# Gated attention block with fused layer norms and sign-weight feed-forward

A Trainium2 kernel in raw Bass, and a series of changes to it. Each change is traced through the code, then its result is given.

The kernel handles four batches of four 128-row tiles; each compute engine runs an unrolled opening for batch 0, then a `Fori(0, B - 1)` loop whose `back(b)` finishes batch b while it starts batch b + 1, and last the rest of batch `B - 1`. TensorE does the projections, scores, transposes, attention and feed-forward products in eight PSUM buffers that serve several purposes in turn. Most matmul operands are split into a rounded high part and a remainder: ScalarE makes most high parts and the exponentials, VectorE makes most remainders, the maxima, most statistics and the combining steps, and GPSIMD makes `xt_lo`, `ctx_lo`, the powers and most of the final additions. The sync engine issues most loads and all stores. Counting semaphores order the engines, so each wait names the count that must have been reached on a semaphore such as `proj_lo`, `xt_hi_done` or `pt_lo_done`.

## The inputs

The reference program's inputs, by name, type and shape:

~~~text
x: float32 [4, 512, 512]
ctx_1024: float32 [4, 512, 256]
g_xattn: float32 [1]
g_ffn: float32 [1]
L0_xattn_Wq: float32 [128, 256]
L0_xattn_bq: float32 [128]
L0_xattn_Wk: float32 [128, 256]
L0_xattn_bk: float32 [128]
L0_ffn_weight: float32 [512, 512]
L0_ffn_gamma: float32 [512]
L0_ffn_beta: float32 [512]
L0_ffn_ln_weight: float32 [512]
L0_ffn_ln_bias: float32 [512]
~~~

## The kernel

This version passes the check below.

~~~python
import concourse.bass as bass
from concourse import mybir
from contextlib import ExitStack
def flamingo_block_kernel(nc, x, x_t, ctx_t, g_xattn, g_ffn, wq_t, bq, wk_t, bk,
                          weight_t, gamma, beta, ln_weight, ln_bias_t, out):
    f32 = mybir.dt.float32
    f32r = mybir.dt.float32r
    ALU = mybir.AluOpType
    ACT = mybir.ActivationFunctionType
    AX = mybir.AxisListType
    P = 128
    B, L, N = x.shape
    C = ctx_t.shape[1]
    D = wq_t.shape[1]
    T = L // P
    KN = N // P
    KC = C // P
    EPS = 1e-5
    WHOLE = 2
    WARM = 7
    HALF = T // 2
    es = ExitStack()
    with es:
        def sb(name, shape, dt=f32):
            return es.enter_context(nc.sbuf_tensor(name, shape, dt))
        def pb(name, shape):
            return es.enter_context(nc.psum_tensor(name, shape, f32))
        def sem(name):
            return es.enter_context(nc.semaphore(name))
        wq_sb = sb("wq_sb", [P, KC, D])
        wk_sb = sb("wk_sb", [P, KC, D])
        wq_hi = sb("wq_hi", [P, KC, D], f32r)
        wq_lo = sb("wq_lo", [P, KC, D], f32r)
        wk_hi = sb("wk_hi", [P, KC, D], f32r)
        wk_lo = sb("wk_lo", [P, KC, D], f32r)
        bqk = sb("bqk", [P, 2])
        w_raw = sb("w_raw", [P, KN, N])
        w_sign = sb("w_sign", [P, KN, N], f32r)
        ln_w = sb("ln_w", [P, N])
        gain = sb("gain", [P, N])
        shift = sb("shift", [P, N])
        shift_h = sb("shift_h", [P, N])
        lnb_col = sb("lnb_col", [P, KN])
        lnb_hi = sb("lnb_hi", [P, KN, P], f32r)
        lnb_lo = sb("lnb_lo", [P, KN, P], f32r)
        gates = sb("gates", [P, 2])
        tanh_g = sb("tanh_g", [P, 2])
        w_maxes = sb("w_maxes", [P, KN])
        w_max = sb("w_max", [P, 1])
        w_scale = sb("w_scale", [P, 1])
        ident = sb("ident", [P, P])
        table_in = sb("table_in", [P, T])
        neg_half = sb("neg_half", [P, T])
        ctx_sb = sb("ctx_sb", [P, B, KC, L])
        ctx_hi = sb("ctx_hi", [P, B - WHOLE, KC, L], f32r)
        ctx_lo = sb("ctx_lo", [P, B - WHOLE, KC, L], f32r)
        x_sb = sb("x_sb", [P, T, N])
        xt_raw = sb("xt_raw", [P, T, KN, P])
        xt_hi = sb("xt_hi", [P, T, KN, P], f32r)
        xt_lo = sb("xt_lo", [P, T, KN, P], f32r)
        q_hi = sb("q_hi", [P, L], f32r)
        q_lo = sb("q_lo", [P, L], f32r)
        q_hi_later = sb("q_hi_later", [P, B, L], f32r)
        q_lo_later = sb("q_lo_later", [P, B, L], f32r)
        k_hi = sb("k_hi", [P, B, L], f32r)
        k_lo = sb("k_lo", [P, B, L], f32r)
        neg_max = sb("neg_max", [P, T])
        row_sum = sb("row_sum", [P, T])
        row_inv = sb("row_inv", [P, T])
        prob = sb("prob", [P, T, L])
        pt_hi = sb("pt_hi", [P, KN, L], f32r)
        pt_lo = sb("pt_lo", [P, KN, L], f32r)
        st1 = sb("st1", [P, T, 6])
        mv1 = sb("mv1", [P, T, 2])
        unread = sb("unread", [P, 2, N])
        neg_mean1 = sb("neg_mean1", [P, T])
        sq_sum1 = sb("sq_sum1", [P, T])
        var1 = sb("var1", [P, T])
        rstd1 = sb("rstd1", [P, T])
        y_scale = sb("y_scale", [P, T])
        y_bias = sb("y_bias", [P, T])
        st2 = sb("st2", [P, T, 6])
        mv2 = sb("mv2", [P, T, 2])
        var2 = sb("var2", [P, T])
        rstd2 = sb("rstd2", [P, T])
        x1 = sb("x1", [P, T, N])
        zw = sb("zw", [P, T, N])
        zt_hi = sb("zt_hi", [P, 2, KN, P], f32r)
        zt_lo = sb("zt_lo", [P, 2, KN, P], f32r)
        ffn = sb("ffn", [P, 3, N])
        ps_score = [pb(f"ps_score{i}", [P, L]) for i in range(2)]
        ps_turn = [pb(f"ps_turn{i}", [P, L]) for i in range(2)]
        ps_y = [pb(f"ps_y{i}", [P, L]) for i in range(2)]
        ps_ffn = [pb(f"ps_ffn{i}", [P, N]) for i in range(2)]
        wq_in = sem("wq_in")
        wk_in = sem("wk_in")
        ctx_in = [[sem(f"ctx_in{b}_{k}") for k in range(KC)] for b in range(B)]
        bias_in = sem("bias_in")
        gates_in = sem("gates_in")
        w_in = [sem(f"w_in{k}") for k in range(KN)]
        rows_in = sem("rows_in")
        table_done = sem("table_done")
        x_in = [sem(f"x_in{t}") for t in range(T)]
        xt_in = [sem(f"xt_in{t}") for t in range(T)]
        out_stored = [sem(f"out_stored{t}") for t in range(T)]
        ident_done = sem("ident_done")
        tanh_done = sem("tanh_done")
        sign_done = sem("sign_done")
        wmax_done = sem("wmax_done")
        scale_done = sem("scale_done")
        half_done = sem("half_done")
        lnb_done = sem("lnb_done")
        gain_done = sem("gain_done")
        shift_done = sem("shift_done")
        w_hi_done = sem("w_hi_done")
        w_lo_done = sem("w_lo_done")
        ctx_hi_done = sem("ctx_hi_done")
        ctx_lo_done = sem("ctx_lo_done")
        proj_ready = sem("proj_ready")
        proj_hi = sem("proj_hi")
        proj_lo = sem("proj_lo")
        q_moved = sem("q_moved")
        score_ready = sem("score_ready")
        pt_ready = sem("pt_ready")
        pt_hi_done = sem("pt_hi_done")
        pt_lo_done = sem("pt_lo_done")
        zt_ready = sem("zt_ready")
        zt_hi_done = sem("zt_hi_done")
        zt_lo_done = sem("zt_lo_done")
        y_ready = sem("y_ready")
        ffn_ready = sem("ffn_ready")
        ffn_evac = sem("ffn_evac")
        max_done = sem("max_done")
        exp_done = sem("exp_done")
        inv_done = sem("inv_done")
        prob_done = sem("prob_done")
        xt_hi_done = sem("xt_hi_done")
        xt_lo_done = sem("xt_lo_done")
        mean1_done = sem("mean1_done")
        square1_done = sem("square1_done")
        var1_done = sem("var1_done")
        scale1_done = sem("scale1_done")
        x_biased = sem("x_biased")
        later_zeroed = sem("later_zeroed")
        rstd1_done = sem("rstd1_done")
        ln1_done = sem("ln1_done")
        x1_done = sem("x1_done")
        stat1 = sem("stat1")
        stat2 = sem("stat2")
        rstd2_done = sem("rstd2_done")
        zw_done = sem("zw_done")
        x1b_done = sem("x1b_done")
        out_done = sem("out_done")
        last_out_done = sem("last_out_done")
        last_stored = sem("last_stored")
        STAT2 = 2 * T + 2
        block = es.enter_context(nc.Block())
        score_first = (ps_score[0], ps_score[1], ps_turn[0], ps_turn[1])
        prob_first = (ps_score[0], ps_score[1], ps_ffn[0], ps_y[1])
        prob_later = (ps_score[0], ps_score[1], ps_y[0], ps_y[1])
        proj_bank = (ps_ffn, ps_y, ps_ffn, ps_turn)
        halves = (slice(0, N // 2), slice(N // 2, N))
        half_bank = (ps_ffn[T % 2], ps_score[0])
        def prob_bank(b, t):
            return (prob_first if isinstance(b, int) else prob_later)[t]
        def score_bank(b, t):
            return score_first[t] if isinstance(b, int) else ps_score[t % 2]
        @block.sync
        def _(sp):
            def load_ctx(b):
                for k in range(KC):
                    sp.dma_start(ctx_sb[:, b, k, :], ctx_t[b, k * P:(k + 1) * P, :]).then_inc(ctx_in[b][k], 16)
            def load_xt(b, t):
                sp.dma_start(xt_raw[:, t, :, :], x_t[b, t, :, :, :]).then_inc(xt_in[t], 16)
            def load_x(b, t):
                sp.dma_start(x_sb[:, t, :], x[b, t * P:(t + 1) * P, :]).then_inc(x_in[t], 16)
            def store(b, t):
                sp.wait_ge(out_done, T * b + t + 1)
                sp.dma_start(out[b, t * P:(t + 1) * P, :], x1[:, t, :]).then_inc(out_stored[t], 16)
            for t in range(T):
                sp.sem_inc(out_stored[t], 16)
            sp.dma_start(wq_sb[:, :, :], wq_t.rearrange("(k p) d -> p k d", p=P)).then_inc(wq_in, 16)
            load_ctx(0)
            sp.dma_start(wk_sb[:, :, :], wk_t.rearrange("(k p) d -> p k d", p=P)).then_inc(wk_in, 16)
            load_ctx(1)
            for t in range(T):
                load_x(0, t)
            for b in range(2, B):
                load_ctx(b)
            for t in range(T):
                load_xt(0, t)
            for k in range(KN):
                sp.dma_start(w_raw[:, k, :], weight_t[k * P:(k + 1) * P, :]).then_inc(w_in[k], 16)
            for row, dst in ((ln_weight, ln_w), (gamma, gain), (beta, shift)):
                sp.dma_start(dst[:, :], row.rearrange("(a n) -> a n", a=1).broadcast_to([P, N]))\
                  .then_inc(rows_in, 16)
            with sp.Fori(0, B - 1) as b:
                for t in range(T):
                    sp.wait_ge(x1_done, T * b + t + 1)
                    load_x(b + 1, t)
                    sp.wait_ge(xt_lo_done, T * b + t + 1)
                    load_xt(b + 1, t)
                for t in range(T):
                    store(b, t)
            for t in range(T - 2):
                store(B - 1, t)
            t = T - 1
            sp.wait_ge(last_out_done, 1)
            sp.dma_start(out[B - 1, (t - 1) * P:t * P, :], x1[:, t - 1, :]).then_inc(out_stored[t - 1], 16)
            for h, cols in enumerate(halves):
                sp.wait_ge(last_out_done, 2 + h)
                sp.dma_start(out[B - 1, t * P:(t + 1) * P, cols], x1[:, t, cols]).then_inc(last_stored, 16)
            sp.wait_ge(last_stored, 32)
            for t in range(T):
                sp.wait_ge(out_stored[t], 16 * (B + 1 if t < T - 1 else B))
        @block.tensor
        def _(pe):
            def project(b, j):
                if proj_bank[b] is ps_turn:
                    pe.wait_ge(exp_done, T)
                bank = proj_bank[b][j]
                if b < WHOLE:
                    for k in range(KC):
                        if j == 0:
                            pe.wait_ge(ctx_in[b][k], 16)
                        mm = pe.matmul(bank[:, :], (wq_sb, wk_sb)[j][:, k, :], ctx_sb[:, b, k, :],
                                       start=(k == 0), stop=(k == KC - 1))
                    mm.then_inc(proj_ready, 1)
                    return
                w_hi, w_lo = ((wq_hi, wq_lo), (wk_hi, wk_lo))[j]
                i = b - WHOLE
                pe.wait_ge(w_lo_done, 2)
                pe.wait_ge(ctx_hi_done, i + 1)
                for n, (lhs, rhs) in enumerate(((w_hi, ctx_hi), (w_lo, ctx_hi), (w_hi, ctx_lo))):
                    if n == 2:
                        pe.wait_ge(ctx_lo_done, i + 1)
                    for k in range(KC):
                        mm = pe.matmul(bank[:, :], lhs[:, k, :], rhs[:, i, k, :],
                                       start=(n == 0 and k == 0), stop=(n == 2 and k == KC - 1))
                mm.then_inc(proj_ready, 1)
            def scores(b, t):
                if isinstance(b, int):
                    if t == 0:
                        pe.wait_ge(proj_lo, 2)
                elif t == 0:
                    pe.wait_ge(q_moved, 2 * b)
                elif t >= 2:
                    pe.wait_ge(exp_done, T * b + t - 1)
                for i, (lhs, rhs) in enumerate(((q_hi, k_hi), (q_hi, k_lo), (q_lo, k_hi))):
                    mm = pe.matmul(score_bank(b, t)[:, :], lhs[:, t * P:(t + 1) * P], rhs[:, b, :],
                                   start=(i == 0), stop=(i == 2))
                mm.then_inc(score_ready, 1)
            def turn(bank, src, ready):
                for k in range(KN):
                    mm = pe.transpose(bank[:, k * P:(k + 1) * P], src[:, k * P:(k + 1) * P], ident[:, :])
                mm.then_inc(ready, 1)
            def turn_prob(b, t):
                pe.wait_ge(prob_done, T * b + t + 1)
                if isinstance(b, int):
                    if t >= 2:
                        pe.wait_ge(proj_lo, (5, 4)[t - 2])
                elif t < 2:
                    pe.wait_ge(exp_done, T * b + t + 3)
                else:
                    pe.wait_ge(x1_done, T * (b - 1) + t + 1)
                turn(prob_bank(b, t), prob[:, t, :], pt_ready)
            def turn_ffn(b, t):
                pe.wait_ge(zw_done, T * b + t + 1)
                turn(ps_turn[t % 2], zw[:, t, :], zt_ready)
            def attend(b, t):
                if t == 0:
                    pe.wait_ge(pt_hi_done, T * (b + 1))
                    if not isinstance(b, int):
                        pe.wait_ge(pt_lo_done, T * b + 3)
                pe.wait_ge(xt_lo_done, T * b + t + 1)
                if t >= 2:
                    pe.wait_ge(x1_done, T * b + t - 1)
                for i, (lhs, rhs) in enumerate(((xt_hi, pt_hi), (xt_lo, pt_hi), (xt_hi, pt_lo))):
                    if t == 0 and i == 2:
                        pe.wait_ge(pt_lo_done, T * (b + 1))
                    for k in range(KN):
                        mm = pe.matmul(ps_y[t % 2][:, :], lhs[:, t, k, :], rhs[:, k, :],
                                       start=(k == 0 and i == 0), stop=(k == KN - 1 and i == 2))
                mm.then_inc(y_ready, 1)
            def feed(b, t):
                pe.wait_ge(zt_hi_done, T * b + t + 1)
                pe.wait_ge(ffn_evac, T * b + max(t, 1))
                for i, lhs in enumerate((zt_hi, zt_lo)):
                    if i == 1:
                        pe.wait_ge(zt_lo_done, T * b + t + 1)
                    for k in range(KN):
                        mm = pe.matmul(ps_ffn[(t + 1) % 2][:, :], lhs[:, t % 2, k, :], w_sign[:, k, :],
                                       start=(k == 0 and i == 0), stop=(k == KN - 1 and i == 1))
                mm.then_inc(ffn_ready, 1)
            def back(b):
                scores(b + 1, 0)
                attend(b, 1)
                scores(b + 1, 1)
                turn_ffn(b, 0)
                attend(b, 2)
                turn_ffn(b, 1)
                scores(b + 1, 2)
                scores(b + 1, 3)
                feed(b, 0)
                attend(b, 3)
                turn_ffn(b, 2)
                turn_prob(b + 1, 0)
                turn_prob(b + 1, 1)
                turn_prob(b + 1, 2)
                feed(b, 1)
                turn_prob(b + 1, 3)
                feed(b, 2)
                turn_ffn(b, 3)
                attend(b + 1, 0)
                feed(b, 3)
            def last(b):
                attend(b, 1)
                turn_ffn(b, 0)
                attend(b, 2)
                turn_ffn(b, 1)
                attend(b, 3)
                feed(b, 0)
                turn_ffn(b, 2)
                feed(b, 1)
                turn_ffn(b, 3)
                feed(b, 2)
                t = T - 1
                pe.wait_ge(zt_lo_done, T * (b + 1))
                pe.wait_ge(ffn_evac, T * b + t)
                for h, cols in enumerate(halves):
                    for k in range(KN):
                        for i, lhs in enumerate((zt_hi, zt_lo)):
                            mm = pe.matmul(half_bank[h][:, cols], lhs[:, t % 2, k, :], w_sign[:, k, cols],
                                           start=(k == 0 and i == 0), stop=(k == KN - 1 and i == 1))
                    mm.then_inc(ffn_ready, 1)
            pe.wait_ge(later_zeroed, 2)
            for _ in range(WARM):
                pe.matmul(ps_score[0][:, :], q_hi_later[:, B - 1, :P], q_lo_later[:, B - 1, :],
                          start=True, stop=True)
            pe.wait_ge(wq_in, 16)
            project(0, 0)
            pe.wait_ge(wk_in, 16)
            project(0, 1)
            project(1, 0)
            for t in range(T):
                scores(0, t)
            project(1, 1)
            project(2, 0)
            project(2, 1)
            pe.wait_ge(ident_done, 2)
            turn_prob(0, 0)
            turn_prob(0, 1)
            project(3, 0)
            turn_prob(0, 2)
            turn_prob(0, 3)
            project(3, 1)
            attend(0, 0)
            pe.wait_ge(proj_lo, 2 * B)
            pe.wait_ge(sign_done, 1)
            pe.wait_ge(lnb_done, 2)
            for k in range(KN):
                for i, lhs in enumerate((lnb_hi, lnb_lo)):
                    mm = pe.matmul(ps_ffn[0][:, :], lhs[:, k, :], w_sign[:, k, :],
                                   start=(k == 0 and i == 0), stop=(k == KN - 1 and i == 1))
            mm.then_inc(ffn_ready, 1)
            with pe.Fori(0, B - 1) as b:
                back(b)
            last(B - 1)
        @block.scalar
        def _(act):
            act.wait_ge(half_done, 1)
            nc.scalar.activation(table_in[:, :], neg_half[:, :], ACT.Tanh).then_inc(table_done, 1)
            act.wait_ge(table_done, 1)
            act.dma_start(bqk[:, 0:1], bq.rearrange("(p a) -> p a", a=1)).then_inc(bias_in, 16)
            act.dma_start(bqk[:, 1:2], bk.rearrange("(p a) -> p a", a=1)).then_inc(bias_in, 16)
            act.dma_start(gates[:, 0:1], g_xattn.rearrange("(a n) -> a n", a=1).broadcast_to([P, 1]))\
               .then_inc(gates_in, 16)
            act.dma_start(gates[:, 1:2], g_ffn.rearrange("(a n) -> a n", a=1).broadcast_to([P, 1]))\
               .then_inc(gates_in, 16)
            act.dma_start(lnb_col[:, :], ln_bias_t[:, :]).then_inc(gates_in, 16)
            def round_qk(b, j):
                dst = ((q_hi[:, :] if b == 0 else q_hi_later[:, b - 1, :]), k_hi[:, b, :])[j]
                act.wait_ge(proj_ready, 2 * b + j + 1)
                nc.scalar.activation(dst, proj_bank[b][j][:, :], ACT.Identity,
                                     bias=bqk[:, j:j + 1]).then_inc(proj_hi, 1)
            def round_ctx(b):
                for k in range(KC):
                    act.wait_ge(ctx_in[b][k], 16)
                nc.scalar.activation(ctx_hi[:, b - WHOLE, :, :], ctx_sb[:, b, :, :], ACT.Copy)\
                         .then_inc(ctx_hi_done, 1)
            def exps(b, t):
                act.wait_ge(max_done, T * b + t + 1)
                nc.scalar.activation(prob[:, t, :], score_bank(b, t)[:, :], ACT.Exp,
                                     bias=neg_max[:, t:t + 1], accum_out=row_sum[:, t:t + 1])\
                         .then_inc(exp_done, 1)
            def normalise(b, t):
                act.wait_ge(inv_done, T * b + t + 1)
                nc.scalar.activation(prob[:, t, :], prob[:, t, :], ACT.Copy,
                                     scale=row_inv[:, t:t + 1]).then_inc(prob_done, 1)
            def split_xt(b, t):
                act.wait_ge(xt_in[t], 16 * (b + 1))
                act.wait_ge(y_ready, T * (b - 1) + t + 1)
                nc.scalar.activation(xt_hi[:, t, :, :], xt_raw[:, t, :, :], ACT.Copy)\
                         .then_inc(xt_hi_done, 1)
            def stats_x(b, t):
                act.wait_ge(x_in[t], 16 * (b + 1))
                nc.scalar.activation(unread[:, 0, :], x_sb[:, t, :], ACT.Copy, scale=-1.0 / N,
                                     accum_out=neg_mean1[:, t:t + 1]).then_inc(mean1_done, 1)
                act.wait_ge(mean1_done, HALF * (b - 1) + t + 1)
                if t > 0:
                    act.wait_ge(square1_done, HALF * (b - 1) + t)
                nc.scalar.activation(unread[:, 1, :], x_sb[:, t, :], ACT.Square, bias=neg_mean1[:, t:t + 1],
                                     accum_out=sq_sum1[:, t:t + 1]).then_inc(square1_done, 1)
            def bias_x(b):
                act.wait_ge(ln1_done, 2 * b + 1)
                for t in range(T):
                    nc.scalar.activation(x_sb[:, t, :], x_sb[:, t, :], ACT.Identity,
                                         bias=y_bias[:, t:t + 1]).then_inc(x_biased, 1)
            def turned_prob_hi(b, t):
                act.wait_ge(pt_ready, T * b + t + 1)
                nc.scalar.activation(pt_hi[:, :, t * P:(t + 1) * P],
                                     prob_bank(b, t)[:, :].rearrange("p (k m) -> p k m", k=KN), ACT.Copy)\
                         .then_inc(pt_hi_done, 1)
            def turned_ffn_hi(b, t):
                act.wait_ge(zt_ready, T * b + t + 1)
                nc.scalar.activation(zt_hi[:, t % 2, :, :],
                                     ps_turn[t % 2][:, :].rearrange("p (k m) -> p k m", k=KN), ACT.Copy)\
                         .then_inc(zt_hi_done, 1)
            def back(b):
                exps(b + 1, 0)
                normalise(b + 1, 0)
                exps(b + 1, 1)
                turned_ffn_hi(b, 0)
                normalise(b + 1, 1)
                turned_ffn_hi(b, 1)
                split_xt(b + 1, 0)
                stats_x(b + 1, 0)
                exps(b + 1, 2)
                exps(b + 1, 3)
                normalise(b + 1, 2)
                normalise(b + 1, 3)
                turned_ffn_hi(b, 2)
                turned_prob_hi(b + 1, 0)
                turned_prob_hi(b + 1, 1)
                turned_prob_hi(b + 1, 2)
                stats_x(b + 1, 1)
                turned_prob_hi(b + 1, 3)
                split_xt(b + 1, 1)
                turned_ffn_hi(b, 3)
                bias_x(b + 1)
                split_xt(b + 1, 2)
                split_xt(b + 1, 3)
            for arrived, w, hi in ((wq_in, wq_sb, wq_hi), (wk_in, wk_sb, wk_hi)):
                act.wait_ge(arrived, 16)
                nc.scalar.activation(hi[:, :, :], w[:, :, :], ACT.Copy).then_inc(w_hi_done, 1)
            act.wait_ge(bias_in, 16 * 2)
            round_qk(0, 0)
            act.wait_ge(gates_in, 16 * 3)
            nc.scalar.activation(tanh_g[:, :], gates[:, :], ACT.Tanh).then_inc(tanh_done, 1)
            round_qk(0, 1)
            nc.scalar.activation(lnb_hi[:, :, :], lnb_col[:, :].unsqueeze(2).broadcast_to([P, KN, P]),
                                 ACT.Copy).then_inc(lnb_done, 1)
            round_qk(1, 0)
            round_ctx(WHOLE)
            exps(0, 0)
            exps(0, 1)
            exps(0, 2)
            exps(0, 3)
            round_qk(1, 1)
            normalise(0, 0)
            normalise(0, 1)
            round_qk(2, 0)
            normalise(0, 2)
            normalise(0, 3)
            round_qk(2, 1)
            for t in range(T):
                turned_prob_hi(0, t)
            round_qk(3, 0)
            for k in range(KN):
                act.wait_ge(w_in[k], 16)
            nc.scalar.activation(w_sign[:, :, :], w_raw[:, :, :], ACT.Sign).then_inc(sign_done, 1)
            round_qk(3, 1)
            bias_x(0)
            act.wait_ge(xt_hi_done, HALF)
            for t in range(HALF, T):
                act.wait_ge(xt_in[t], 16)
                nc.scalar.activation(xt_hi[:, t, :, :], xt_raw[:, t, :, :], ACT.Copy).then_inc(xt_hi_done, 1)
            act.wait_ge(rows_in, 48)
            nc.scalar.activation(shift[:, :], shift[:, :], ACT.Copy, scale=tanh_g[:, 1:2])\
                     .then_inc(shift_done, 1)
            act.wait_ge(ffn_ready, 1)
            nc.scalar.activation(shift_h[:, :], ps_ffn[0][:, :], ACT.Copy).then_inc(ffn_evac, 1)
            with act.Fori(0, B - 1) as b:
                back(b)
            for t in range(T):
                turned_ffn_hi(B - 1, t)
        @block.vector
        def _(dve):
            def row_max(b, t):
                dve.wait_ge(score_ready, T * b + t + 1)
                nc.vector.tensor_reduce(neg_max[:, t:t + 1], score_bank(b, t)[:, :], AX.X, ALU.max,
                                        negate=True).then_inc(max_done, 1)
            def invert(b, t):
                dve.wait_ge(exp_done, T * b + t + 1)
                nc.vector.reciprocal(row_inv[:, t:t + 1], row_sum[:, t:t + 1]).then_inc(inv_done, 1)
            def rest_qk(b, j):
                dst = ((q_lo[:, :] if b == 0 else q_lo_later[:, b - 1, :]), k_lo[:, b, :])[j]
                hi = ((q_hi[:, :] if b == 0 else q_hi_later[:, b - 1, :]), k_hi[:, b, :])[j]
                dve.wait_ge(proj_hi, 2 * b + j + 1)
                nc.vector.scalar_tensor_tensor(out=dst, in0=proj_bank[b][j][:, :], scalar=bqk[:, j:j + 1],
                                               in1=hi.bitcast(f32), op0=ALU.add, op1=ALU.subtract)\
                         .then_inc(proj_lo, 1)
            def round_ctx(b):
                for k in range(KC):
                    dve.wait_ge(ctx_in[b][k], 16)
                nc.vector.tensor_copy(ctx_hi[:, b - WHOLE, :, :], ctx_sb[:, b, :, :]).then_inc(ctx_hi_done, 1)
            def stats_x(b, tiles):
                for t in tiles:
                    dve.wait_ge(x_in[t], 16 * (b + 1))
                    nc.vector.bn_stats(st1[:, t, :], x_sb[:, t, :]).then_inc(stat1, 1)
                dve.drain()
                for t in tiles:
                    nc.vector.bn_aggr(mv1[:, t, :], st1[:, t, :]).then_inc(stat1, 1)
            def move_q(b):
                nc.vector.tensor_copy(q_hi[:, :], q_hi_later[:, b, :]).then_inc(q_moved, 1)
                nc.vector.tensor_copy(q_lo[:, :], q_lo_later[:, b, :]).then_inc(q_moved, 1)
            def var_x(b):
                first = isinstance(b, int)
                cols = slice(0 if first else HALF, T)
                if not first:
                    dve.wait_ge(square1_done, HALF * b)
                    nc.vector.tensor_scalar(var1[:, :HALF], sq_sum1[:, :HALF], 1.0 / N, EPS,
                                            ALU.mult, ALU.add).then_inc(var1_done, 1)
                dve.wait_ge(stat1, 2 * T + 2 * HALF * b)
                nc.vector.tensor_scalar(var1[:, cols], mv1[:, cols, 1], EPS, None, ALU.add)\
                         .then_inc(var1_done, 1)
            def scale_x(b):
                first = isinstance(b, int)
                cols = slice(0 if first else HALF, T)
                dve.wait_ge(rstd1_done, b + 1)
                nc.vector.tensor_scalar(y_scale[:, :], rstd1[:, :], tanh_g[:, 0:1], None, ALU.mult)\
                         .then_inc(scale1_done, 1)
                dve.wait_ge(scale1_done, b + 1)
                if not first:
                    nc.vector.tensor_tensor(y_bias[:, :HALF], neg_mean1[:, :HALF], y_scale[:, :HALF],
                                            ALU.mult).then_inc(ln1_done, 1)
                nc.vector.scalar_tensor_tensor(out=y_bias[:, cols], in0=mv1[:, cols, 0], scalar=-1.0,
                                               in1=y_scale[:, cols], op0=ALU.mult, op1=ALU.mult)\
                         .then_inc(ln1_done, 1)
            def add_y(b, t):
                dve.wait_ge(out_stored[t], 16 * (b + 1))
                dve.wait_ge(x_biased, T * b + t + 1)
                dve.wait_ge(y_ready, T * b + t + 1)
                nc.vector.scalar_tensor_tensor(out=x1[:, t, :], in0=ps_y[t % 2][:, :],
                                               scalar=y_scale[:, t:t + 1], in1=x_sb[:, t, :],
                                               op0=ALU.mult, op1=ALU.add).then_inc(x1_done, 1)
            def mean_x1(b, t):
                dve.wait_ge(x1_done, T * b + t + 1)
                nc.vector.bn_stats(st2[:, t, :], x1[:, t, :]).then_inc(stat2, 1)
                dve.drain()
                nc.vector.bn_aggr(mv2[:, t, :], st2[:, t, :]).then_inc(stat2, 1)
            def centre(b, t):
                dve.wait_ge(stat2, STAT2 * b + 2 * t + 2 + t // HALF)
                nc.vector.scalar_tensor_tensor(out=zw[:, t, :], in0=x1[:, t, :], scalar=mv2[:, t, 0:1],
                                               in1=ln_w[:, :], op0=ALU.subtract, op1=ALU.mult)\
                         .then_inc(zw_done, 1)
            def var_both(b, half):
                cols = slice(half * HALF, (half + 1) * HALF)
                nc.vector.tensor_scalar(var2[:, cols], mv2[:, cols, 1], 1.0 + EPS, EPS * EPS,
                                        ALU.mult, ALU.add).then_inc(stat2, 1)
            def turned_prob_lo(b, t):
                dve.wait_ge(pt_hi_done, T * b + t + 1)
                cols = slice(t * P, (t + 1) * P)
                nc.vector.tensor_tensor(pt_lo[:, :, cols], prob_bank(b, t)[:, :].rearrange("p (k m) -> p k m", k=KN),
                                        pt_hi[:, :, cols].bitcast(f32), ALU.subtract).then_inc(pt_lo_done, 1)
            def turned_ffn_lo(b, t):
                dve.wait_ge(zt_hi_done, T * b + t + 1)
                nc.vector.tensor_tensor(zt_lo[:, t % 2, :, :],
                                        ps_turn[t % 2][:, :].rearrange("p (k m) -> p k m", k=KN),
                                        zt_hi[:, t % 2, :, :].bitcast(f32), ALU.subtract).then_inc(zt_lo_done, 1)
            def scale_ffn(b, t):
                dve.wait_ge(ffn_ready, 1 + T * b + t + 1)
                if t % HALF == 0:
                    dve.wait_ge(rstd2_done, 2 * b + t // HALF + 1)
                if t >= 2:
                    dve.wait_ge(out_done, T * b + t - 1)
                nc.vector.scalar_tensor_tensor(out=ffn[:, t % 2, :], in0=ps_ffn[(t + 1) % 2][:, :],
                                               scalar=rstd2[:, t:t + 1], in1=gain[:, :],
                                               op0=ALU.mult, op1=ALU.mult).then_inc(ffn_evac, 1)
            def back(b):
                row_max(b + 1, 0)
                mean_x1(b, 0)
                centre(b, 0)
                invert(b + 1, 0)
                add_y(b, 1)
                row_max(b + 1, 1)
                mean_x1(b, 1)
                centre(b, 1)
                invert(b + 1, 1)
                var_both(b, 0)
                turned_ffn_lo(b, 0)
                add_y(b, 2)
                row_max(b + 1, 2)
                turned_ffn_lo(b, 1)
                row_max(b + 1, 3)
                mean_x1(b, 2)
                invert(b + 1, 2)
                centre(b, 2)
                invert(b + 1, 3)
                move_q(b + 1)
                scale_ffn(b, 0)
                add_y(b, 3)
                mean_x1(b, 3)
                turned_ffn_lo(b, 2)
                turned_prob_lo(b + 1, 0)
                centre(b, 3)
                var_both(b, 1)
                turned_prob_lo(b + 1, 1)
                turned_prob_lo(b + 1, 2)
                turned_prob_lo(b + 1, 3)
                stats_x(b + 1, range(HALF, T))
                var_x(b + 1)
                scale_ffn(b, 1)
                turned_ffn_lo(b, 3)
                scale_x(b + 1)
                scale_ffn(b, 2)
                add_y(b + 1, 0)
                scale_ffn(b, 3)
            def weight_max(k):
                dve.wait_ge(w_in[k], 16)
                nc.vector.tensor_reduce(w_maxes[:, k:k + 1], w_raw[:, k, :], AX.X, ALU.max,
                                        apply_absolute_value=True).then_inc(wmax_done, 1)
            def last(b):
                mean_x1(b, 0)
                centre(b, 0)
                add_y(b, 1)
                mean_x1(b, 1)
                centre(b, 1)
                var_both(b, 0)
                turned_ffn_lo(b, 0)
                add_y(b, 2)
                mean_x1(b, 2)
                centre(b, 2)
                turned_ffn_lo(b, 1)
                add_y(b, 3)
                mean_x1(b, 3)
                centre(b, 3)
                var_both(b, 1)
                turned_ffn_lo(b, 2)
                scale_ffn(b, 0)
                scale_ffn(b, 1)
                turned_ffn_lo(b, 3)
                scale_ffn(b, 2)
                dve.wait_ge(ffn_evac, 1 + T * b + 3)
                dve.wait_ge(x1b_done, T * b + 3)
                nc.vector.tensor_tensor(x1[:, 2, :], x1[:, 2, :], ffn[:, 0, :], ALU.add)\
                         .then_inc(last_out_done, 1)
                dve.wait_ge(x1b_done, T * b + 4)
                t = T - 1
                for h, cols in enumerate(halves):
                    dve.wait_ge(ffn_ready, 1 + T * b + t + 1 + h)
                    nc.vector.scalar_tensor_tensor(out=ffn[:, 2, cols], in0=half_bank[h][:, cols],
                                                   scalar=rstd2[:, t:t + 1], in1=gain[:, cols],
                                                   op0=ALU.mult, op1=ALU.mult).then_inc(ffn_evac, 1)
                    dve.wait_ge(ffn_evac, 1 + T * b + t + 1 + h)
                    nc.vector.tensor_tensor(x1[:, t, cols], x1[:, t, cols], ffn[:, 2, cols], ALU.add)\
                             .then_inc(last_out_done, 1)
            nc.vector.memset(q_lo_later[:, B - 1, :].bitcast(f32), 0.0).then_inc(later_zeroed, 1)
            for j, (w, hi, lo) in enumerate(((wq_sb, wq_hi, wq_lo), (wk_sb, wk_hi, wk_lo))):
                dve.wait_ge(w_hi_done, j + 1)
                nc.vector.tensor_tensor(lo[:, :, :], w[:, :, :], hi[:, :, :].bitcast(f32), ALU.subtract)\
                         .then_inc(w_lo_done, 1)
            dve.wait_ge(bias_in, 16 * 2)
            rest_qk(0, 0)
            stats_x(0, (0,))
            rest_qk(0, 1)
            for t in range(T):
                row_max(0, t)
            rest_qk(1, 0)
            for t in range(T):
                invert(0, t)
            for b in range(WHOLE + 1, B):
                round_ctx(b)
            rest_qk(1, 1)
            stats_x(0, range(1, T))
            var_x(0)
            rest_qk(2, 0)
            weight_max(0)
            rest_qk(2, 1)
            for t in range(T):
                turned_prob_lo(0, t)
            dve.wait_ge(tanh_done, 1)
            scale_x(0)
            rest_qk(3, 0)
            rest_qk(3, 1)
            dve.wait_ge(later_zeroed, 2)
            move_q(0)
            add_y(0, 0)
            weight_max(1)
            weight_max(2)
            weight_max(3)
            dve.wait_ge(wmax_done, KN)
            nc.vector.tensor_reduce(w_max[:, :], w_maxes[:, :], AX.X, ALU.max).then_inc(wmax_done, 1)
            dve.wait_ge(rows_in, 48)
            with dve.Fori(0, B - 1) as b:
                back(b)
            last(B - 1)
        @block.gpsimd
        def _(pool):
            def split_xt(b, t):
                pool.wait_ge(xt_hi_done, T * b + t + 1)
                nc.gpsimd.tensor_tensor(xt_lo[:, t, :, :], xt_raw[:, t, :, :],
                                        xt_hi[:, t, :, :].bitcast(f32), ALU.subtract).then_inc(xt_lo_done, 1)
            def add_shift(b, t):
                pool.wait_ge(zw_done, T * b + t + 1)
                nc.gpsimd.tensor_tensor(x1[:, t, :], x1[:, t, :], shift[:, :], ALU.add).then_inc(x1b_done, 1)
            def add_ffn(b, t):
                pool.wait_ge(ffn_evac, 1 + T * b + t + 1)
                pool.wait_ge(x1b_done, T * b + t + 1)
                nc.gpsimd.tensor_tensor(x1[:, t, :], x1[:, t, :], ffn[:, t % 2, :], ALU.add)\
                         .then_inc(out_done, 1)
            def power1(b):
                pool.wait_ge(var1_done, 2 * b + 1)
                nc.gpsimd.tensor_tensor(rstd1[:, :], var1[:, :], neg_half[:, :], ALU.pow)\
                         .then_inc(rstd1_done, 1)
            def power2(b, half):
                pool.wait_ge(stat2, STAT2 * b + (half + 1) * (2 * HALF + 1))
                cols = slice(half * HALF, (half + 1) * HALF)
                nc.gpsimd.tensor_tensor(rstd2[:, cols], var2[:, cols], neg_half[:, cols], ALU.pow)\
                         .then_inc(rstd2_done, 1)
            def back(b):
                add_shift(b, 0)
                add_shift(b, 1)
                power2(b, 0)
                split_xt(b + 1, 0)
                add_shift(b, 2)
                add_ffn(b, 0)
                add_shift(b, 3)
                power2(b, 1)
                split_xt(b + 1, 1)
                power1(b + 1)
                add_ffn(b, 1)
                add_ffn(b, 2)
                add_ffn(b, 3)
                split_xt(b + 1, 2)
                split_xt(b + 1, 3)
            def last(b):
                add_shift(b, 0)
                add_shift(b, 1)
                power2(b, 0)
                add_shift(b, 2)
                power2(b, 1)
                add_ffn(b, 0)
                add_shift(b, 3)
                add_ffn(b, 1)
            nc.gpsimd.memset(neg_half[:, :], -0.5).then_inc(half_done, 1)
            nc.gpsimd.memset(q_hi_later[:, B - 1, :].bitcast(f32), 0.0).then_inc(later_zeroed, 1)
            nc.gpsimd.memset(ident[:, :], 0.0).then_inc(ident_done, 1)
            pool.wait_ge(ident_done, 1)
            nc.gpsimd.affine_select(out=ident[:, :], in_=ident[:, :], compare_op=ALU.not_equal, fill=1.0,
                                    base=0, pattern=[[-1, P]], channel_multiplier=1).then_inc(ident_done, 1)
            pool.wait_ge(lnb_done, 1)
            nc.gpsimd.tensor_tensor(lnb_lo[:, :, :], lnb_col[:, :].unsqueeze(2).broadcast_to([P, KN, P]),
                                    lnb_hi[:, :, :].bitcast(f32), ALU.subtract).then_inc(lnb_done, 1)
            for b in range(WHOLE, B):
                pool.wait_ge(ctx_hi_done, b - WHOLE + 1)
                nc.gpsimd.tensor_tensor(ctx_lo[:, b - WHOLE, :, :], ctx_sb[:, b, :, :],
                                        ctx_hi[:, b - WHOLE, :, :].bitcast(f32), ALU.subtract)\
                         .then_inc(ctx_lo_done, 1)
            for t in range(HALF):
                pool.wait_ge(xt_in[t], 16)
                nc.gpsimd.tensor_copy(xt_hi[:, t, :, :], xt_raw[:, t, :, :]).then_inc(xt_hi_done, 1)
                split_xt(0, t)
                if t == 0:
                    pool.wait_ge(half_done, 1)
                    power1(0)
            pool.wait_ge(wmax_done, KN + 1)
            nc.gpsimd.partition_all_reduce(w_scale[:, :], w_max[:, :], P, bass.bass_isa.ReduceOp.max)\
                     .then_inc(scale_done, 1)
            for t in range(HALF, T):
                split_xt(0, t)
            pool.wait_ge(scale_done, 1)
            pool.wait_ge(tanh_done, 1)
            nc.gpsimd.tensor_tensor(w_scale[:, :], w_scale[:, :], tanh_g[:, 1:2], ALU.mult)\
                     .then_inc(scale_done, 1)
            pool.wait_ge(rows_in, 48)
            pool.wait_ge(scale_done, 2)
            nc.gpsimd.tensor_tensor(gain[:, :], gain[:, :], w_scale[:, 0:1].broadcast_to([P, N]), ALU.mult)\
                     .then_inc(gain_done, 1)
            pool.wait_ge(gain_done, 1)
            pool.wait_ge(ffn_evac, 1)
            nc.gpsimd.tensor_tensor(shift_h[:, :], shift_h[:, :], gain[:, :], ALU.mult).then_inc(shift_done, 1)
            pool.wait_ge(shift_done, 2)
            nc.gpsimd.tensor_tensor(shift[:, :], shift[:, :], shift_h[:, :], ALU.add).then_inc(shift_done, 1)
            pool.wait_ge(shift_done, 3)
            with pool.Fori(0, B - 1) as b:
                back(b)
            last(B - 1)
def kernel(x, ctx_1024, g_xattn, g_ffn, L0_xattn_Wq, L0_xattn_bq, L0_xattn_Wk, L0_xattn_bk,
           L0_ffn_weight, L0_ffn_gamma, L0_ffn_beta, L0_ffn_ln_weight, L0_ffn_ln_bias):
    import numpy as _np
    import concourse.bacc as _bacc
    from concourse import mybir as _mybir
    from concourse.bass_utils import run_bass_kernel_spmd as _run
    x = _np.asarray(x)
    B, L, N = x.shape
    P = 128
    x_t = x.reshape(B, L // P, P, N // P, P).transpose(0, 1, 4, 3, 2)
    feeds = {
        "x": x,
        "x_t": x_t,
        "ctx_t": _np.asarray(ctx_1024).transpose(0, 2, 1),
        "g_xattn": g_xattn,
        "g_ffn": g_ffn,
        "wq_t": _np.asarray(L0_xattn_Wq).T,
        "bq": L0_xattn_bq,
        "wk_t": _np.asarray(L0_xattn_Wk).T,
        "bk": L0_xattn_bk,
        "weight_t": _np.asarray(L0_ffn_weight).T,
        "gamma": L0_ffn_gamma,
        "beta": L0_ffn_beta,
        "ln_weight": L0_ffn_ln_weight,
        "ln_bias_t": _np.asarray(L0_ffn_ln_bias).reshape(N // P, P).T,
    }
    nc = _bacc.Bacc("TRN2", target_bir_lowering=False, num_devices=1)
    arrays, args = {}, []
    for name, a in feeds.items():
        a = _np.ascontiguousarray(a)
        arrays[f"in_{name}_dram"] = a
        args.append(nc.dram_tensor(f"in_{name}_dram", a.shape, _mybir.dt.from_np(a.dtype),
                                   kind="ExternalInput").ap())
    out = nc.dram_tensor("out_dram", (B, L, N), _mybir.dt.from_np(x.dtype), kind="ExternalOutput").ap()
    flamingo_block_kernel(nc, *args, out)
    r = _run(nc, [arrays], core_ids=[0])
    return r.results[0]["out_dram"]
~~~

## The check

Each version is built for the chip and then run in the instruction-level simulator with its race detector on. The run must end, and the outputs must be finite and agree with the reference within bounds. A version can fail by a data race (a PSUM bank conflict among them), a semaphore race, a deadlock, NaN or inf, wrong values, a read of memory that it has not written, or a refusal by the build. The simulator fills memory that was never written with NaN and refuses most reads of bytes that still belong to an earlier tile.

## Change 1, to the kernel above

~~~diff
--- before.py
+++ after.py
@@ -270,8 +270,7 @@
             def attend(b, t):
                 if t == 0:
                     pe.wait_ge(pt_hi_done, T * (b + 1))
-                    if not isinstance(b, int):
-                        pe.wait_ge(pt_lo_done, T * b + 3)
+                    pe.wait_ge(pt_lo_done, T * b + 3)
                 pe.wait_ge(xt_lo_done, T * b + t + 1)
                 if t >= 2:
                     pe.wait_ge(x1_done, T * b + t - 1)
@@ -348,11 +347,9 @@
             project(2, 0)
             project(2, 1)
             pe.wait_ge(ident_done, 2)
-            turn_prob(0, 0)
-            turn_prob(0, 1)
+            for t in range(T):
+                turn_prob(0, t)
             project(3, 0)
-            turn_prob(0, 2)
-            turn_prob(0, 3)
             project(3, 1)
             attend(0, 0)
             pe.wait_ge(proj_lo, 2 * B)
~~~

The change queues all four turn_prob(0, t) calls ahead of project(3, 0) and makes attend wait on pt_lo_done at t == 0 for the first batch too. Two things are to be checked: whether every wait in the four turns and in attend(0, 0) can be met by work queued ahead of it, and whether ps_ffn[0] and ps_y[1] are fully read before turn_prob(0, 2) and turn_prob(0, 3) overwrite them.

TensorE now issues `project(2, 0)`, `project(2, 1)`, the four turns, `project(3, 0)`, `project(3, 1)` and `attend(0, 0)`. The turns wait for `prob_done` 1 to 4, the last two also for `proj_lo` 5 and 4. ScalarE's `normalise(0, 3)` stands behind `round_qk(2, 0)`, which needs `proj_ready` 5 from `project(2, 0)`; VectorE's `rest_qk(2, 0)` needs that same projection. `turned_prob_hi(0, t)` precedes `round_qk(3, 0)`, and `turned_prob_lo(0, t)` precedes `rest_qk(3, 0)`. The four `pt_hi_done` and four `pt_lo_done` counts thus need nothing from `project(3, 0)`, and `attend(0, 0)` gets its 3, then its 4, from work queued ahead.

`ps_ffn[0]` last held `project(2, 0)`. Its second reader, `rest_qk(2, 0)`, first waits for `proj_hi` 5, which is ScalarE's read, and is the fifth increment of `proj_lo`; 5 therefore follows both reads. `ps_y[1]` last held `project(1, 1)`, whose `rest_qk(1, 1)` waits for `proj_hi` 4 and makes `proj_lo` 4. `turn_prob(0, 3)` waits for that count, so both banks are fully read before they are overwritten.

Verdict: it passes the check.

Result: the version passed the check.

## Change 2, to the kernel above

~~~diff
--- before.py
+++ after.py
@@ -461,7 +461,6 @@
             nc.scalar.activation(lnb_hi[:, :, :], lnb_col[:, :].unsqueeze(2).broadcast_to([P, KN, P]),
                                  ACT.Copy).then_inc(lnb_done, 1)
             round_qk(1, 0)
-            round_ctx(WHOLE)
             exps(0, 0)
             exps(0, 1)
             exps(0, 2)
@@ -481,10 +480,6 @@
             nc.scalar.activation(w_sign[:, :, :], w_raw[:, :, :], ACT.Sign).then_inc(sign_done, 1)
             round_qk(3, 1)
             bias_x(0)
-            act.wait_ge(xt_hi_done, HALF)
-            for t in range(HALF, T):
-                act.wait_ge(xt_in[t], 16)
-                nc.scalar.activation(xt_hi[:, t, :, :], xt_raw[:, t, :, :], ACT.Copy).then_inc(xt_hi_done, 1)
             act.wait_ge(rows_in, 48)
             nc.scalar.activation(shift[:, :], shift[:, :], ACT.Copy, scale=tanh_g[:, 1:2])\
                      .then_inc(shift_done, 1)
~~~

The change removes from ScalarE's opening the call round_ctx(WHOLE) and the copies of xt_raw into xt_hi for tiles HALF to T - 1, with their waits. Two things are to be checked: whether every slice of ctx_hi is written before project reads it and ctx_hi_done reaches each awaited count, and whether those xt_hi tiles are written and xt_hi_done reaches the counts split_xt awaits.

`ctx_hi` has `B - WHOLE` = 2 slices. VectorE's loop `for b in range(WHOLE + 1, B)` calls `round_ctx` for batch 3 alone, which writes slice 1 and raises `ctx_hi_done` to 1. With ScalarE's call gone, no instruction writes slice 0. TensorE's `project(2, 0)` has `i = b - WHOLE` = 0 and waits for `ctx_hi_done` 1, and GPSIMD's first `ctx_lo` subtraction waits for 1 too. The increment for slice 1 meets both waits, and each then reads `ctx_hi` slice 0, which was never written.

For `xt_hi`, only GPSIMD's `for t in range(HALF)` copies remain, so `xt_hi_done` could not pass 2 in the opening while `split_xt(0, t)` needs 3 and 4 for the remaining tiles. GPSIMD's second `ctx_lo` subtraction and `project(3, 0)` need `ctx_hi_done` 2, which is never reached, so GPSIMD does not even come to its `xt_hi` copies. These are stalls, and none of them stands ahead of the reads of slice 0. The reads of slice 0 need just the count of 1 that does arrive, so the unwritten `ctx_hi` is read first.

Verdict: it reads memory that it has not written, or goes out of bounds.

Result: the version read memory that it had not written, or went out of bounds.

~~~text
RuntimeError: Attempt to read data for sbuf tensor ctx_hi (id: 31) accessed memory that's uninitialized
~~~

## Change 3, on top of change 1

~~~diff
--- before.py
+++ after.py
@@ -156,13 +156,10 @@
         STAT2 = 2 * T + 2
         block = es.enter_context(nc.Block())
         score_first = (ps_score[0], ps_score[1], ps_turn[0], ps_turn[1])
-        prob_first = (ps_score[0], ps_score[1], ps_ffn[0], ps_y[1])
-        prob_later = (ps_score[0], ps_score[1], ps_y[0], ps_y[1])
-        proj_bank = (ps_ffn, ps_y, ps_ffn, ps_turn)
+        prob_turn = (ps_score[0], ps_score[1], ps_y[0], ps_y[1])
+        proj_bank = (ps_ffn, ps_y, ps_ffn, ps_ffn)
         halves = (slice(0, N // 2), slice(N // 2, N))
         half_bank = (ps_ffn[T % 2], ps_score[0])
-        def prob_bank(b, t):
-            return (prob_first if isinstance(b, int) else prob_later)[t]
         def score_bank(b, t):
             return score_first[t] if isinstance(b, int) else ps_score[t % 2]
         @block.sync
@@ -216,8 +213,8 @@
         @block.tensor
         def _(pe):
             def project(b, j):
-                if proj_bank[b] is ps_turn:
-                    pe.wait_ge(exp_done, T)
+                if b > 2:
+                    pe.wait_ge(proj_lo, 2 * (b - 1) + j + 1)
                 bank = proj_bank[b][j]
                 if b < WHOLE:
                     for k in range(KC):
@@ -258,12 +255,12 @@
                 pe.wait_ge(prob_done, T * b + t + 1)
                 if isinstance(b, int):
                     if t >= 2:
-                        pe.wait_ge(proj_lo, (5, 4)[t - 2])
+                        pe.wait_ge(proj_lo, 4)
                 elif t < 2:
                     pe.wait_ge(exp_done, T * b + t + 3)
                 else:
                     pe.wait_ge(x1_done, T * (b - 1) + t + 1)
-                turn(prob_bank(b, t), prob[:, t, :], pt_ready)
+                turn(prob_turn[t], prob[:, t, :], pt_ready)
             def turn_ffn(b, t):
                 pe.wait_ge(zw_done, T * b + t + 1)
                 turn(ps_turn[t % 2], zw[:, t, :], zt_ready)
@@ -380,11 +377,6 @@
                 act.wait_ge(proj_ready, 2 * b + j + 1)
                 nc.scalar.activation(dst, proj_bank[b][j][:, :], ACT.Identity,
                                      bias=bqk[:, j:j + 1]).then_inc(proj_hi, 1)
-            def round_ctx(b):
-                for k in range(KC):
-                    act.wait_ge(ctx_in[b][k], 16)
-                nc.scalar.activation(ctx_hi[:, b - WHOLE, :, :], ctx_sb[:, b, :, :], ACT.Copy)\
-                         .then_inc(ctx_hi_done, 1)
             def exps(b, t):
                 act.wait_ge(max_done, T * b + t + 1)
                 nc.scalar.activation(prob[:, t, :], score_bank(b, t)[:, :], ACT.Exp,
@@ -416,7 +408,7 @@
             def turned_prob_hi(b, t):
                 act.wait_ge(pt_ready, T * b + t + 1)
                 nc.scalar.activation(pt_hi[:, :, t * P:(t + 1) * P],
-                                     prob_bank(b, t)[:, :].rearrange("p (k m) -> p k m", k=KN), ACT.Copy)\
+                                     prob_turn[t][:, :].rearrange("p (k m) -> p k m", k=KN), ACT.Copy)\
                          .then_inc(pt_hi_done, 1)
             def turned_ffn_hi(b, t):
                 act.wait_ge(zt_ready, T * b + t + 1)
@@ -458,7 +450,6 @@
             nc.scalar.activation(lnb_hi[:, :, :], lnb_col[:, :].unsqueeze(2).broadcast_to([P, KN, P]),
                                  ACT.Copy).then_inc(lnb_done, 1)
             round_qk(1, 0)
-            round_ctx(WHOLE)
             exps(0, 0)
             exps(0, 1)
             exps(0, 2)
@@ -478,10 +469,6 @@
             nc.scalar.activation(w_sign[:, :, :], w_raw[:, :, :], ACT.Sign).then_inc(sign_done, 1)
             round_qk(3, 1)
             bias_x(0)
-            act.wait_ge(xt_hi_done, HALF)
-            for t in range(HALF, T):
-                act.wait_ge(xt_in[t], 16)
-                nc.scalar.activation(xt_hi[:, t, :, :], xt_raw[:, t, :, :], ACT.Copy).then_inc(xt_hi_done, 1)
             act.wait_ge(rows_in, 48)
             nc.scalar.activation(shift[:, :], shift[:, :], ACT.Copy, scale=tanh_g[:, 1:2])\
                      .then_inc(shift_done, 1)
@@ -568,7 +555,7 @@
             def turned_prob_lo(b, t):
                 dve.wait_ge(pt_hi_done, T * b + t + 1)
                 cols = slice(t * P, (t + 1) * P)
-                nc.vector.tensor_tensor(pt_lo[:, :, cols], prob_bank(b, t)[:, :].rearrange("p (k m) -> p k m", k=KN),
+                nc.vector.tensor_tensor(pt_lo[:, :, cols], prob_turn[t][:, :].rearrange("p (k m) -> p k m", k=KN),
                                         pt_hi[:, :, cols].bitcast(f32), ALU.subtract).then_inc(pt_lo_done, 1)
             def turned_ffn_lo(b, t):
                 dve.wait_ge(zt_hi_done, T * b + t + 1)
@@ -671,6 +658,7 @@
             rest_qk(0, 0)
             stats_x(0, (0,))
             rest_qk(0, 1)
+            round_ctx(WHOLE)
             for t in range(T):
                 row_max(0, t)
             rest_qk(1, 0)
@@ -683,22 +671,26 @@
             var_x(0)
             rest_qk(2, 0)
             weight_max(0)
+            weight_max(1)
             rest_qk(2, 1)
             for t in range(T):
                 turned_prob_lo(0, t)
             dve.wait_ge(tanh_done, 1)
             scale_x(0)
             rest_qk(3, 0)
+            weight_max(2)
+            weight_max(3)
+            dve.wait_ge(wmax_done, KN)
+            nc.vector.tensor_reduce(w_max[:, :], w_maxes[:, :], AX.X, ALU.max).then_inc(wmax_done, 1)
             rest_qk(3, 1)
             dve.wait_ge(later_zeroed, 2)
             move_q(0)
             add_y(0, 0)
-            weight_max(1)
-            weight_max(2)
-            weight_max(3)
-            dve.wait_ge(wmax_done, KN)
-            nc.vector.tensor_reduce(w_max[:, :], w_maxes[:, :], AX.X, ALU.max).then_inc(wmax_done, 1)
             dve.wait_ge(rows_in, 48)
+            dve.wait_ge(scale_done, 1)
+            nc.vector.tensor_scalar(gain[:, :], gain[:, :], w_scale[:, 0:1], tanh_g[:, 1:2],
+                                    ALU.mult, ALU.mult).then_inc(gain_done, 1)
+            dve.wait_ge(gain_done, 1)
             with dve.Fori(0, B - 1) as b:
                 back(b)
             last(B - 1)
@@ -764,7 +756,7 @@
                 nc.gpsimd.tensor_tensor(ctx_lo[:, b - WHOLE, :, :], ctx_sb[:, b, :, :],
                                         ctx_hi[:, b - WHOLE, :, :].bitcast(f32), ALU.subtract)\
                          .then_inc(ctx_lo_done, 1)
-            for t in range(HALF):
+            for t in range(T):
                 pool.wait_ge(xt_in[t], 16)
                 nc.gpsimd.tensor_copy(xt_hi[:, t, :, :], xt_raw[:, t, :, :]).then_inc(xt_hi_done, 1)
                 split_xt(0, t)
~~~

The change moves the first batch's third turn to ps_y[0] and project(3, j) to ps_ffn, shifts ctx_hi and xt_hi rounding from ScalarE to VectorE and GPSIMD, reorders weight_max, and scales gain on VectorE. Two things are to be checked: whether xt_lo_done rises once per tile before the loop, and whether gain receives each factor once, with accesses to gain and w_scale ordered between VectorE and GPSIMD.

GPSIMD's loop over `T` issues a copy and a `split_xt(0, t)` per tile, taking `xt_lo_done` to 4. The loop `for t in range(HALF, T):` after `partition_all_reduce` still repeats two subtractions, taking it to 6. Each repeat waits only for `xt_hi_done`. GPSIMD has by then passed its wait for 4, met by the copy of tile `T - 1`, which is queued behind the first subtraction of tile `HALF`. The first subtraction of tile `T - 1` is queued after that copy, so no wait covers it.

The Trainium skill's "GPSIMD Engine Reference" says completion of one Pool instruction does not hold back the next. No semaphore orders the two writes of `xt_lo[:, T - 1]`: a data race. A count of 6 also meets the waits for 5 and 6 in `attend(1, 0)` and `attend(1, 1)` too early.

`gain` is multiplied by `w_scale` and `tanh_g` on VectorE and by the gated `w_scale` on GPSIMD, with no order between them. GPSIMD's part is queued after the repeated subtractions, so `xt_lo` clashes first.

Verdict: it fails with a data race.

Result: the version failed with a data race.

~~~text
RaceCondition: Single-core race (core 0)
WRITE(xt_lo) without proper synchronization with prior op WRITE(xt_lo) which is Pool instruction #21, but this WRITE is only synchronized with Pool instructions through #20.
Prior Instruction I-1157 :  PL TensorTensor wait:S[xt_hi_done]>=4 out=[dt.float32r@xt_lo_set+1536:[[2048, 128], [1, 512]]] in=[dt.float32@xt_raw_set+1536:[[2048, 128], [1, 512]], dt.float32@xt_hi_set+1536:[[2048, 128], [1, 512]]] op=AluOpType.subtract  update:S[xt_lo_done]++1
Current Instruction I-1163 :  PL TensorTensor wait:S[xt_hi_done]>=4 out=[dt.float32r@xt_lo_set+1536:[[2048, 128], [1, 512]]] in=[dt.float32@xt_raw_set+1536:[[2048, 128], [1, 512]], dt.float32@xt_hi_set+1536:[[2048, 128], [1, 512]]] op=AluOpType.subtract  update:S[xt_lo_done]++1
~~~
